# A change to a kernel

A Trainium2 kernel in Tile. Each change is traced through the code before it is run; then its result is given, and at the end why.

## The inputs

From the reference program:

~~~python
kernel_name = 'mk_cond_seq_d1_seqx_r2_4bd396'
~~~

The reference program's inputs, by name, type and shape:

~~~text
x: float32 [8, 1024, 512]
cond_1024: float32 [8, 512]
L0_cond_Wqkv: float32 [512, 1536]
L0_cond_Wproj: float32 [512, 512]
L0_cond_bproj: float32 [512]
L0_cond_W1: float32 [512, 2048]
L0_cond_b1: float32 [2048]
L0_cond_W2: float32 [2048, 512]
L0_cond_b2: float32 [512]
L0_cond_g1: float32 [512]
L0_cond_be1: float32 [512]
L0_cond_g2: float32 [512]
L0_cond_be2: float32 [512]
L0_cond_Wada: float32 [512, 3072]
L0_cond_bada: float32 [3072]
~~~

## The kernel

This version passes the check below. Parts that the changes do not touch are left out, as marked.

~~~python
from contextlib import ExitStack
import concourse.bass as bass
import concourse.tile as tile
from concourse import mybir
from concourse.bass import ts
from concourse.masks import make_causal_mask, make_identity
from concourse._compat import with_exitstack
F32 = mybir.dt.float32
BF16 = mybir.dt.bfloat16
AF = mybir.ActivationFunctionType
ALU = mybir.AluOpType
AX = mybir.AxisListType
# ... lines 13 to 36 left out
):
    nc = tc.nc
    B, T, D = x.shape
    HD = W1.shape[1]
    P = 128
    hd = D // H
    scale = float(hd) ** -0.5
    TB = 512
    NTT = TB // P
    NHALF = T // TB
    NC = D // P
# ... lines 48 to 50 left out
    NQ = HD // D
    HB = D // 2
# ... lines 53 to 57 left out
    xrp = ctx.enter_context(tc.tile_pool(name="xrp", bufs=2))
    pp = ctx.enter_context(tc.tile_pool(name="pp", bufs=1))
    rowp = ctx.enter_context(tc.tile_pool(name="rowp", bufs=1))
    tmp = ctx.enter_context(tc.tile_pool(name="tmp", bufs=2))
    small = ctx.enter_context(tc.tile_pool(name="small", bufs=2))
    kept = ctx.enter_context(tc.tile_pool(name="kept", bufs=1, space=bass.MemoryType.DRAM))
    ps_st = ctx.enter_context(tc.tile_pool(name="ps_st", bufs=1, space=PSUM))
    ps_po = ctx.enter_context(tc.tile_pool(name="ps_po", bufs=1, space=PSUM))
    ps_l = ctx.enter_context(tc.tile_pool(name="ps_l", bufs=1, space=PSUM))
    ctx.enter_context(tc.manual_schedule())
    blocks = [(b, h) for b in range(B) for h in range(NHALF)]
    NB = len(blocks)
    now = {"PE": 0.0, "DVE": 0.0, "ACT": 0.0, "POOL": 0.0, "SP": 0.0, "DMA": 0.0}
    written, left = {}, {}
    shape = [None]
    pool_spans = []
    NEVER = float("inf")
# ... lines 75 to 79 left out
    def due(reads=(), writes=()):
        t = 0.0
        for k in reads:
            t = max(t, written.get(k, 0.0))
        for k in writes:
            t = max(t, left.get(k, 0.0))
        return t
    def note(engine, ns, reads=(), writes=(), port=False):
        start = max(now[engine], due(reads, writes))
        if port:
            start = max([start] + [b for a, b in pool_spans if a <= start < b])
        end = start + ns
        now[engine] = end
        if engine == "POOL":
            pool_spans.append((start, end))
            del pool_spans[:-16]
        for k in reads:
            left[k] = max(left.get(k, 0.0), end + SYNC)
        for k in writes:
            written[k] = end + SYNC
        return end
    def note_dma(ns, reads=(), writes=(), after=0.0):
        begun = max(now["SP"], due(reads, ()), after)
        now["SP"] = begun + ISSUE
        now["DMA"] = max(begun + BEGIN, now["DMA"]) + ns
        for k in writes:
            written[k] = now["DMA"] + LAND
    def note_pe(ns, form, reads=(), writes=()):
        now["PE"] = max(now["PE"], due(reads, writes))
# ... lines 109 to 111 left out
        note("PE", ns, reads)
# ... lines 113 to 115 left out
    def note_act(ns, func, reads=(), writes=()):
        if func is not None and table[0] != func:
            table[0] = func
            ns += TABLE
        note("ACT", ns, reads, writes)
    def sooner(reads, writes, dve, act):
        t = due(reads, writes)
        return "DVE" if max(now["DVE"], t) + dve <= max(now["ACT"], t) + act else "ACT"
    margin = [1500]
    def either(out, a, b, op, reads, writes):
        n = 1
        for d in out.shape[1:]:
            n *= d
        on_dve, on_pool = 60 + 1.24 * n, 120 + 2.28 * n
        t = due(reads, writes)
        if max(now["DVE"], t) + on_dve + margin[0] < max(now["POOL"], t) + on_pool:
            nc.vector.tensor_tensor(out, a, b, op)
            note("DVE", on_dve, reads, writes, port=True)
        else:
            nc.gpsimd.tensor_tensor(out, a, b, op)
            note("POOL", on_pool, reads, writes)
    banks = [ps_l.tile([P, TB], F32, tag=f"l{i}", name=f"bank_{i}") for i in range(3)]
    live = [False] * len(banks)
    BANK = "a bank"
    def bank_at():
        free = [left.get(("l", i), 0.0) for i in range(3) if not live[i]]
        return min(free, default=NEVER)
    def lin_bank():
        i = min(
            (i for i in range(3) if not live[i]),
            key=lambda i: left.get(("l", i), 0.0),
        )
        live[i] = True
        return i
    def copy_out(dst, bank, src, writes=(), last=True):
        key = ("l", bank)
        if sooner([key], writes, 690, 585) == "DVE":
            nc.vector.tensor_copy(dst, src)
            note("DVE", 690, [key], writes)
        else:
            nc.scalar.copy(dst, src)
            note_act(585, None, [key], writes)
        live[bank] = not last
    def combine_out(out, bank, src, other, reads=(), writes=(), op=ALU.add, last=True):
        ready = due([("l", bank)], writes)
        if op is ALU.add and out is not other and max(now["DVE"], ready) > max(now["ACT"], ready) + 3500:
            nc.scalar.copy(out, src)
            note_act(585, None, [("l", bank)], writes)
            either(out, out, other, op, [*reads, *writes], writes)
        else:
            nc.vector.tensor_tensor(out, src, other, op)
            note("DVE", 690, [("l", bank), *reads], writes)
        live[bank] = not last
    def matmul(ps, lhsT, rhs, start, stop, reads=(), bank=None):
        for j in range(HPG):
            r = slice(j * hd, (j + 1) * hd)
            columns = lhsT[:, r] if len(lhsT.shape) == 2 else lhsT[:, j, :]
            nc.tensor.matmul(
                ps[r, :], columns, rhs, start=start, stop=stop, skip_group_check=True
# ... lines 175 to 178 left out
        note_pe(2 * COLUMN * n, "columns", reads, [] if bank is None else [("l", bank)])
    MM = 853
# ... lines 181 to 184 left out
    def quarter(w, i, kh, fh):
        r0, f0 = kh * HB, i * D + fh * HB
        if w is W2:
            r0, f0 = kh * (HD // 2) + i * HB, fh * HB
        return w[r0 : r0 + HB, f0 : f0 + HB].rearrange("(k p) n -> p k n", p=P)
    def mlp_steps(n):
        return [("u", n, i) for i in range(NQ)] + [("d", n, part) for part in range(4)]
    plan = {
        -1: [("mod", 0), ("mod", 1), ("sums", "k", 0), ("norm_columns_a",), ("at", 0)]
        + [("load_xa", 1), ("sums", "q", 0), ("k", 0), ("norm_a", 1), ("q", 0)]
        + [("sums", "v", 0), ("at", 1), ("v", 0)],
# ... lines 196 to 199 left out
    for w in range(1, NB):
        n = w - 1
        m = mlp_steps(n)
        even = blocks[n][1] == 0
        rows_a = [("rows", blocks[n][0], "a")] if even else []
        rows_m = [("rows", blocks[n][0], "m")] if even else []
        own = m[:1] + ([("load_xa", w + 2)] if w + 2 < NB else []) + m[1:3]
        own += [("norm_a", w + 2)] if w + 2 < NB else []
        if w == NB - 1:
            steps = late[:2] + rows_a + [("proj", n), ("mt", n)] + late[2:]
            steps += rows_m + own + m[3:5] + [("load_xr", w)]
            late = m[5:]
        else:
            steps = late + [("v", w)] + rows_a + [("proj", n), ("mt", n), ("k", w + 1)]
            if w > 3 and blocks[w][1]:
                steps = late[:-1] + rows_a + [("proj", n), ("mt", n)] + late[-1:] + [("k", w + 1)]
            if w == 2:
                steps = late + [("v", w), ("k", w + 1)] + rows_a + [("proj", n), ("mt", n)]
            if w == 1:
                steps = rows_a + [("k", w + 1), ("proj", n), ("mt", n)]
            early_v = [("v", w + 1)] if w > 2 and not blocks[w][1] else []
            steps += early_v + [("q", w + 1)] + rows_m + own
            at = [("at", w + 2)] if w + 2 < NB else []
            if blocks[w][1] == 0:
                steps += m[3:5] + [("load_xr", w)]
                late = m[5:6] + at + m[6:]
            else:
                steps += m[3:5] + [("load_xr", w)] + m[5:6] + at
                late = m[6:]
        plan[w] = steps
    n = NB - 1
# ... lines 231 to 240 stand in the diff
    AT = {"A11": (0, 0), "A12": (1, 0), "A22": (1, 1)}
    FULL = {"A11": (0, 0), "A12": (1, 0), "A21": (0, 1), "A22": (1, 1)}
    RAW = ((0, 0), (1, 0), (0, 1), (1, 1))
    GATES = {"a": (2, bproj), "m": (5, b2)}
    def raw_step(step):
        return step[0] in ("k", "q", "v") and step[1] == 0
    def pieces_of(step):
        kind = step[0]
        if kind == "mod":
            return [(Wada, step[1], kh, fh) for kh, fh in RAW]
        if kind == "gates":
# ... lines 252 to 258 stand in the diff
                (W2, i, *AT[a]) if a in AT else (W2, i, a)
                for a in DOWN_ORDER[step[2]]
                for i in range(NQ)
            ]
        if kind == "sums":
# ... lines 264 to 277 stand in the diff
    ring, used, taken = [], set(), [0]
    freed = {}
    def fetch():
        while len(ring) < len(order) and (len(ring) < RING or len(ring) - RING in used):
            i = len(ring)
            at = order[i]
            is_sum = isinstance(at[2], str)
            if is_sum and (id(at[0]), *at[1:]) not in kept_sums:
                return
            w = wp.tile([P, D], F32, tag="w", name=f"w_{i}")
            note_dma(680, [], [("w", i)], freed.get(i - RING, 0.0) + 300)
            if len(at) == 4:
                nc.sync.dma_start(w.rearrange("p (k n) -> p k n", n=HB), quarter(*at))
            elif is_sum:
                nc.sync.dma_start(w, kept_sums[id(at[0]), at[1], at[2]])
            else:
                nc.sync.dma_start(w, rows_of(*at))
            ring.append(w)
# ... lines 296 to 303 left out
    def release(*indices):
        used.update(indices)
# ... lines 306 to 308 left out
    def halves(i):
        return piece(i).rearrange("p (k n) -> p k n", n=HB)
    cond_sb = tmp.tile([P, TB], F32, tag="y", name="cond_sb")[:B, :]
    nc.sync.dma_start(cond_sb, cond)
    vecs = [(g1, NC), (be1, NC), (g2, NC), (be2, NC), (bproj, NC), (b2, NC), (b1, NF), (bada, NMOD)]
    n_rows = sum(n for _, n in vecs)
    rows = tmp.tile([P, TB], F32, tag="y", name="rows")[:n_rows, :P]
    at, r0 = [], 0
    for v, n in vecs:
        nc.scalar.dma_start(rows[r0 : r0 + n, :], v.rearrange("(c p) -> c p", p=P))
        at.append(r0)
        r0 += n
    O_G1, O_BE1, O_G2, O_BE2, O_BPROJ, O_B2, O_B1, O_BADA = at
    by_pe = {"a0", "a1", "m0", "m1", f"m{NB - 2}", f"m{NB - 1}"}
    Q = P // NTT
    def hat_tile(key):
        return tmp.tile([P, NTT, D], F32, tag="hat", name=f"hat_{key}", bufs=1)
    def load_x(n):
        b, h = blocks[n]
        rows = hat_tile(f"a{n}")
        written["hat free"] = NEVER
        for t in range(NTT):
# ... lines 331 to 335 left out
            note_dma(3600, [], [("x", f"a{n}")])
# ... lines 337 to 355 left out
    cond_act = tmp.tile([P, TB], F32, tag="top", name="cond_act", bufs=1)[:B, :]
# ... lines 357 to 370 left out
    def modulation(i):
        at = take(4)
# ... lines 373 to 375 left out
        part = {kf: halves(j) for kf, j in zip(RAW, at)}
        yield [("w", i) for i in at], [BANK]
        bank = lin_bank()
        pm = banks[bank][:, : NC * B].rearrange("p (c b) -> p c b", b=B)
        for c in range(NC):
            for k in range(NC):
                w = part[k // 2, c // 2][:, k % 2, ts(c % 2, P)]
                matmul(pm[:, c, :], w, condT[:, k, :], k == 0, k == NC - 1, [("w", i) for i in at], bank)
                note("PE", 90)
                yield [], []
        release(*at)
        combine_out(
# ... lines 388 to 390 left out
            cols[:, O_BADA + i * NC : O_BADA + (i + 1) * NC].unsqueeze(2).to_broadcast([P, NC, B]),
        )
    def half(i, size):
        return slice(i * size, (i + 1) * size)
    def spread(o):
        return cols[:, o : o + NC].unsqueeze(2).to_broadcast([P, NC, B])
    def norm_columns(name, shift_at, gain_at, o_g, o_b):
# ... lines 398 to 401 left out
        nc.vector.tensor_tensor(gain, one_plus, spread(o_g), ALU.mult)
        nc.vector.tensor_tensor(shift, one_plus, spread(o_b), ALU.mult)
# ... lines 404 to 406 left out
    gate_rows = {}
    kept_rows = {}
    def gates(kind):
        i, bias = GATES[kind]
        at = take(4)
# ... lines 412 to 414 left out
        part = {kf: halves(j) for kf, j in zip(RAW, at)}
        b_gate = tmp.tile([P, D], F32, tag="y", name=f"b_gate_{kind}")[:B, :]
        b_out = tmp.tile([P, D], F32, tag="y", name=f"b_out_{kind}")[:B, :]
        nc.sync.dma_start(b_gate, bada[i * D : (i + 1) * D].unsqueeze(0).to_broadcast([B, D]))
        nc.sync.dma_start(b_out, bias.unsqueeze(0).to_broadcast([B, D]))
        note_dma(200)
        note_dma(200)
        yield [("w", i) for i in at], [BANK]
        bank = lin_bank()
        ps = banks[bank][:B, :]
        for fh in range(2):
            for k in range(NC):
                if fh + k:
                    yield [], []
                nc.tensor.matmul(
                    ps[:, half(fh, HB)], condT[:, k, :], part[k // 2, fh][:, k % 2, :],
                    start=fh + k == 0, stop=k == NC - 1, skip_group_check=True,
                )
                note_pe(2 * COLUMN * HB, "columns", [], [("l", bank)])
        release(*at)
        combine_out(b_gate, bank, ps, b_gate)
        nc.vector.tensor_tensor(b_out, b_out, b_gate, ALU.mult)
        note("DVE", 700, [], [("gate", kind)], port=True)
        for name, row in ((f"g{kind}", b_gate), (f"gb{kind}", b_out)):
            kept_rows[name] = kept.tile([B, D], F32, tag=f"kept_{name}", name=f"kept_{name}")
            nc.sync.dma_start(kept_rows[name], row)
            note_dma(200, [("gate", kind)])
    def gate_broadcasts(b, kind):
        name = f"g{kind}"
        row = rowp.tile([P, D], F32, tag=f"row{name}", name=f"row_{name}_{b}")
        nc.sync.dma_start(row, kept_rows[name][b : b + 1, :].to_broadcast([P, D]))
        gate_rows[name] = row
        note_dma(900, [], [("row", name)])
    def bias_row(n, kind):
        b = blocks[n][0]
        row = rowp.tile([P, D], F32, tag="rowgb", name=f"row_gb{kind}_{n}")
        nc.sync.dma_start(row, kept_rows[f"gb{kind}"][b : b + 1, :].to_broadcast([P, D]))
        gate_rows[f"gb{kind}"] = row
        note_dma(900, ["rowgb free"], [("row", f"gb{kind}", n)])
    jobs = []
    def add_job(job, reads, first=False):
        at = sum(1 for other in jobs if other[2]) if first else len(jobs)
        jobs.insert(at, (job, reads, first))
    def run_jobs(everything=False):
        while jobs and (
            everything or (now["DVE"] <= now["PE"] and due(jobs[0][1]) <= now["PE"])
        ):
            jobs.pop(0)[0]()
    act_jobs = []
    def run_act_jobs(everything=False):
        while act_jobs and (
            everything or (min(now["ACT"], now["DVE"]) <= now["PE"] + 1500 and due(act_jobs[0][1]) <= now["PE"])
        ):
            act_jobs.pop(0)[0]()
    pool_jobs = []
    def run_pool_jobs(everything=False):
        while pool_jobs and (
            everything or (now["POOL"] <= now["PE"] and due(pool_jobs[0][1]) <= now["PE"])
        ):
            pool_jobs.pop(0)[0]()
    excursions = []
    alone = [True]
    def excursion(job, reads, first=False):
# ... lines 478 to 481 left out
    def run_excursions(limit=None):
        n = len(excursions) if limit is None else min(limit, len(excursions))
        for _ in range(n):
            excursions.pop(0)[0]()
    def hurry():
        while jobs and due(jobs[0][1]) <= now["PE"] + 500:
            jobs.pop(0)[0]()
        while act_jobs and due(act_jobs[0][1]) <= now["PE"] + 500:
            act_jobs.pop(0)[0]()
        while excursions and due(excursions[0][1]) <= now["PE"] + 500:
            excursions.pop(0)[0]()
    hats = {}
    def normalize(tiles, key, sources):
        for t in range(NTT):
            written["hat", key, t] = NEVER
        free = ["hat free"] if key[0] == "m" else []
# ... lines 498 to 500 left out
        def statistics(t):
            st = small.tile([P, nc.vector.BN_STATS_DIM], F32, tag="st", name=f"st_{key}_{t}")
            nc.vector.bn_stats(st, tiles[:, t, :])
            nc.vector.bn_aggr(mv[:, t, :], st)
            note("DVE", 850, [sources[t]], [("mv", key)])
# ... lines 506 to 513 left out
            for i in range(NTT):
                act_jobs.append((lambda i=i: apply_tile(i), [("rstd", key), *free]))
        def root():
# ... lines 517 to 519 left out
            nc.vector.scalar_tensor_tensor(offset, mv[:, :, 0], -1.0, rstd, ALU.mult, ALU.mult)
            note("DVE", 360, [("rstd", key)], [("rstd", key)], port=True)
        def power():
            nc.gpsimd.tensor_scalar(rstd, mv[:, :, 1], EPS, None, ALU.add)
            nc.gpsimd.tensor_tensor(rstd, rstd, minus_half, ALU.pow)
            nc.gpsimd.tensor_scalar(offset, mv[:, :, 0], -1.0, None, ALU.mult)
            nc.gpsimd.tensor_tensor(offset, offset, rstd, ALU.mult)
            note("POOL", 1500, [("mv", key)], [("rstd", key)])
        to = [None]
        def apply_tile(t):
# ... lines 530 to 532 left out
            reads, writes = [("rstd", key)], [("hat", key, t)]
            if (key == "a0" and t % 2) if alone[0] else sooner(reads, writes, 700, 800) == "DVE":
                nc.vector.tensor_scalar(
                    xh, xt, rstd[:, t : t + 1], offset[:, t : t + 1], ALU.mult, ALU.add
                )
                note("DVE", 700, reads, writes, port=True)
# ... lines 539 to 545 left out
    def normalize_tile(xt, key, t, source):
        mv = small.tile([P, 2], F32, tag="mv1", name=f"mv_{key}_{t}")
        rstd = small.tile([P, 1], F32, tag="rstd1", name=f"rstd_{key}_{t}")
        offset = small.tile([P, 1], F32, tag="offset1", name=f"offset_{key}_{t}")
        st = small.tile([P, nc.vector.BN_STATS_DIM], F32, tag="st", name=f"st_{key}_{t}")
        nc.vector.bn_stats(st, xt)
        nc.vector.bn_aggr(mv, st)
        note("DVE", 850, [source], [("mv", key, t)])
        nc.scalar.activation(rstd, mv[:, 1:2], AF.Sqrt, bias=eps)
        note_act(300, "sqrt", [("mv", key, t)], [("rstd", key, t)])
        written["hat", key, t] = NEVER
        def apply():
            nc.vector.reciprocal(rstd, rstd)
            nc.vector.scalar_tensor_tensor(offset, mv[:, 0:1], -1.0, rstd, ALU.mult, ALU.mult)
            note("DVE", 360, [("rstd", key, t)], [("rstd", key, t)], port=True)
# ... lines 561 to 563 left out
            note_act(800, None, [("rstd", key, t)], [("hat", key, t)])
        return apply
    def turn(key, rows, xm):
        small_blocks = xm.rearrange("p c n -> p (c n)")
        by_tile = small_blocks.rearrange("p (m h t i) -> p h m t i", m=NTT, h=NC, t=NTT)
        written["blocks", key] = NEVER
        def turn_tile(t):
            into = by_tile[:, :, :, t, :]
            nc.vector.transpose(into, rows[:, t, :].rearrange("p (h m i) -> p h m i", m=NTT, i=Q))
            done = [("blocks", key)] if t == NTT - 1 else []
            note("DVE", 620, [("hat", key, t)], done)
        for t in range(NTT):
            add_job(lambda t=t: turn_tile(t), [("hat", key, t)], key[0] == "m")
        yield [("blocks", key)], []
        held = kept.tile([P, NTT * D], F32, tag=f"held_{turns[0] % 2}", name=f"held_{key}")
        turns[0] += 1
        nc.sync.dma_start(held, small_blocks)
        note_dma(2600, [("blocks", key)], [("held", key)])
        yield [("held", key)], []
        for m in range(NTT):
            some = held[:, ts(m, D)].rearrange("(a i) d -> i a d", i=Q)
            nc.sync.dma_start(rows[ts(m, Q), :, :], some)
            note_dma(1250, [("held", key)], [("turned", key)])
        yield [("turned", key)], []
    HOLDING = 8000
    turns = [0]
    def modulated(key, gain, shift, b, guards):
        for t in ("B11", "B21", "B22", "T1", "T2", "T3", "T4"):
            written[key, t] = NEVER
        turned = key not in by_pe
        if turned:
            yield [*(("hat", key, t) for t in range(NTT)), *guards], []
# ... lines 596 to 603 stand in the diff
            "B11": xm[:, one, left_half],
            "B21": xm[:, two, left_half],
            "B22": xm[:, two, right_half],
            "T1": xm[:, one, right_half],
            "T2": sums[:, 0, :, :],
            "T3": sums[:, 1, :, :],
            "T4": sums[:, 2, :, :],
        }
        xm_of[key] = part
        at = {t: (key, t) for t in part}
        if turned:
            yield from turn(key, got, xm)
        for c in range(NC):
            if turned:
                if c:
                    yield [("turned", key)], []
                source, out = ("turned", key), xm[:, c, :].rearrange("p (a x) -> p a x", x=P)
                values = got[:, :, ts(c, P)]
                if key[0] == "m":
                    out = xm[:, c, :].rearrange("p (t a x) -> p t a x", t=2, a=NTT)
                    values = values.rearrange("p a (t x) -> p t a x", t=2)
            else:
                if c:
                    yield [("hat", key, 0)], [BANK]
                bank = lin_bank()
                source, out, values = ("l", bank), xm[:, c, :], banks[bank]
                for t in range(NTT):
                    if t:
                        yield [("hat", key, t)], []
                    nc.tensor.transpose(banks[bank][:, ts(t, P)], got[:, t, ts(c, P)], ident)
                    note_pe(TR, "whole", [("hat", key, t)], [("l", bank)])
            writes = [at["B11"], at["T1"]] if c < 2 else [at["B21"], at["B22"]]
            if sooner([source], writes, 770, 780) == "DVE":
                nc.vector.tensor_scalar(
                    out, values, gain[:, c, b : b + 1], shift[:, c, b : b + 1],
                    ALU.mult, ALU.add,
                )
                note("DVE", 770, [source], writes, port=turned)
# ... lines 642 to 649 left out
            if c == NC - 1 and key[0] == "a":
                written["hat free"] = 0.0
            if c == 1:
                nc.vector.tensor_tensor(part["T1"], part["T1"], part["B11"], ALU.subtract)
                note("DVE", 700, [at["B11"], at["T1"]], [at["T1"]], port=True)
        nc.vector.tensor_tensor(part["T2"], part["B22"], part["T1"], ALU.subtract)
        note("DVE", 700, [at["B22"], at["T1"]], [at["T2"]], port=True)
        for out, a, b in (("T3", "T2", "B11"), ("T4", "B21", "T2")):
            either(part[out], part[a], part[b], ALU.subtract, [at[a], at[b]], [at[out]])
    def accumulate(pairs, reads=(), close=True, uses=(), free=False):
        yield [*reads, *(("w", i) for i in uses[:1])], [BANK]
        bank = lin_bank()
        for i, (lhsT, rhs) in enumerate(pairs):
            if i:
                yield [], []
            landed = [("w", i) for i in uses[i : i + 1]]
            matmul(banks[bank], lhsT, rhs, i == 0, close and i == len(pairs) - 1, [*reads, *landed], bank)
            if free:
                freed[uses[i]] = now["PE"]
        return bank
    qTs, kTs, vs = {}, {}, {}
    projected, valued = set(), set()
# ... lines 672 to 678 stand in the diff
        nc.sync.dma_start(at, piece)
        note_dma(680, reads)
    def weight_sums(step, part):
        w, i = source_of(step)
        stage = act.tile([P, NC, TB], F32, tag="hT", name=f"sums_{step[0]}_{i}", bufs=NQ)
        got = {"A11": part[0, 0], "A12": part[1, 0], "A21": part[0, 1], "A22": part[1, 1]}
        for j, (out, a, b, op) in enumerate(SUMS):
            got[out] = stage[:, j, :].rearrange("p (k n) -> p k n", n=HB)
            nc.gpsimd.tensor_tensor(got[out], got[a], got[b], op)
            keys = [("sums", *step, x) for x in (a, b)]
            note("POOL", 1290, keys, [("sums", *step, out)])
            keep(w, i, out, stage[:, j, :], [("sums", *step, out)])
        return got
# ... lines 692 to 698 stand in the diff
            got = {}
            for j, kf in enumerate(RAW):
# ... lines 701 to 708 stand in the diff
                load(*todo.pop(0))
            w, i, got, ready = loaded.pop(0)
            if (w is W2, i) == (True, 0):
# ... lines 712 to 720 stand in the diff
            if not everything and (
                now["PE"] < prepared[0][1] or min(now["POOL"], now["DVE"]) > now["PE"]
            ):
                return
            try:
                prepared[0][1] = next(prepared[0][0])
            except StopIteration:
                prepared[0] = None
                written["prepared"] = 0.0
    summed = {}
    def sum_weights(step):
        at = take(4)
        part = {kf: halves(j) for kf, j in zip(RAW, at)}
        w = weight_sums(step, part)
# ... lines 735 to 741 stand in the diff
            at, w = summed.pop(step)
            at_of = {}
        else:
            at = take(len(ORDER))
            w = {}
            at_of = dict(zip(ORDER, at))
        def product(a, t, bank=None):
            start = bank is None
            reads = [(x, t)] + ([("sums", *step, a)] if raw and a[0] == "S" else [])
            reads += [("w", at_of[a])] if a in at_of else []
            for i in range(2):
                for k in range(2):
                    if i + k:
                        yield [], []
                    elif start:
                        yield reads, [BANK]
                        bank = lin_bank()
                    else:
                        yield reads, [("l", bank)]
                    if a in at_of and a not in w:
                        w[a] = halves(at_of[a])
                    first, second = w[a][:, k, :], xm_of[x][t][:, k, :]
                    lhsT, rhs = (second, first) if row else (first, second)
                    matmul(
                        banks[bank][:, ts(i, HB)], lhsT[:, ts(i, P)], rhs,
                        start and i + k == 0, k == 1, reads, bank,
                    )
            if a in at_of:
                release(at_of[a])
            return bank
        def blocks_of(bank):
# ... lines 773 to 778 stand in the diff
        copy_out(p1, a, blocks_of(a), [k1], last=False)
        before = tail_key[0]
# ... lines 781 to 787 stand in the diff
        u2 = partial("u2")
# ... lines 789 to 806 stand in the diff
            done()
        written[key] = NEVER
        tail_key[0] = key
        start(tail())
    def project_T(step, store, pool, tag, done):
        n = step[1]
        if tag == "kT" and n == 3:
            dst = act.tile([P, NC, TB], F32, tag="hT", name=f"{tag}_early_{n}", bufs=NQ)
            done = lambda: start(move_k(n))
        else:
            dst = pool.tile([P, NC, TB], F32, tag=tag, name=f"{tag}_{n}")
        store[n] = dst
        yield from strassen(
            step,
            f"a{n}",
            lambda f, t: dst[:, half(f, 2), half(t, HB)],
            (tag, n),
            False,
            done,
        )
    def project_v(step):
        n = step[1]
        early = n == 2
        if not early:
            yield [("free for v", n)], []
        def valued_now():
            valued.add(n)
            written["v done", n] = 0.0
            if early:
                start(move_v(n))
        if early:
            v = act.tile([P, NTT, D], F32, tag="hT", name=f"v_early_{n}", bufs=NQ)
        else:
            v = kvp.tile([P, NTT, D], F32, tag="v", name=f"v_{n}", bufs=2)
        vs[n] = v
        yield from strassen(
            step,
            f"a{n}",
            lambda f, t: v[:, half(t, 2), half(f, HB)],
# ... lines 846 to 849 left out
    def move_k(n):
        yield [("free for v", n - 1)], []
# ... lines 852 to 854 left out
        yield [("kT moved", n)], []
        kTs[n] = k
    def move_v(n):
        yield [("free for v", n)], []
        v = kvp.tile([P, NTT, D], F32, tag="v", name=f"v_{n}", bufs=2)
        nc.sync.dma_start(v, vs[n])
        written["v moved", n] = now["PE"] + LANDING
        yield [("v moved", n)], []
        vs[n] = v
    residual = {}
    y_count, y_keys = [0], {}
    def y_key(kind, new=False):
        if kind not in y_keys or new:
            y_keys[kind] = ("y", y_count[0] % 2)
            y_count[0] += 1
        return y_keys[kind]
# ... lines 871 to 877 stand in the diff
        tiles = [residual[n][:, t, :] for t in range(NTT)]
        last = n == NB - 1
        begun = []
        def begin(t):
            bank = yield from accumulate(
                [(attT[:, c, ts(t, P)], piece(at[c])) for c in range(NC - 1)], [("att", n)], False
            )
            begun.append(bank)
        for t, xt in enumerate(tiles):
            if pool_jobs and not last:
                pool_jobs.pop(0)[0]()
            if last:
                while len(begun) <= max(t, 1):
                    yield from begin(len(begun))
                bank = begun[t]
                yield [("att", n, t)], []
                matmul(
                    banks[bank], attT[:, NC - 1, ts(t, P)], piece(at[NC - 1]), False, True,
                    [("att", n, t)], bank,
                )
            else:
                bank = yield from accumulate(
                    [(attT[:, c, ts(t, P)], piece(at[c])) for c in range(NC)],
                    [("att", n)], uses=at, free=t == NTT - 1,
                )
            y = tmp.tile([P, D], F32, tag="y", name=f"y_{n}_{t}", bufs=2)
            ky = y_key("proj", True)
            combine_out(y, bank, banks[bank], gate_rows["ga"], [("row", "ga")], [ky], ALU.mult)
            if last:
                run_pool_jobs(True)
                nc.vector.tensor_tensor(xt, xt, y, ALU.add)
                note("DVE", 700, [ky, ("xr", n, t)], [("xr", n, t)], port=True)
                following = normalize_tile(xt, f"m{n}", t, ("xr", n, t))
# ... lines 911 to 913 left out
            else:
                add_to(xt, y, [ky], [("xr", n, t)])
        if last:
            pending()
        release(*at)
        run_pool_jobs(True)
        def next_row():
            yield ["rowgb free"], []
            bias_row(n, "m")
        written["row", "gbm", n] = NEVER
        start(next_row())
        if not last:
            normalize(residual[n], f"m{n}", [("xr", n, t) for t in range(NTT)])
    def up(step):
        _, n, q = step
# ... lines 929 to 936 left out
        def finished():
            if q == NQ - 1:
                written["m used", n] = 0.0
            excursion(gelu, [("h", n, q)], first=True)
        if (n, q) == (0, 0):
            yield ["prepared up"], []
        if (n, q) == (NB - 1, 0):
            yield [("down done", n - 1)], []
        written["g", n, q] = NEVER
        hT = act.tile([P, NC, TB], F32, tag="hT", name=f"hT_{n}_{q}", bufs=NQ)
        hTs[n, q] = hT
        yield from strassen(
            step,
            f"m{n}",
            lambda f, t: hT[:, half(f, 2), half(t, HB)],
# ... lines 952 to 956 left out
    def settle(n, f, t, y, ky):
        c = half(f, HB)
        gate = gate_rows["gm"][:, c].unsqueeze(1).to_broadcast([P, 2, HB])
        keys = [("xr", n, 2 * t), ("xr", n, 2 * t + 1)]
        add_to(y, gate, [("row", "gm")], [ky], ALU.mult)
        add_to(residual[n][:, half(t, 2), c], y, [ky], keys)
    unstored = {}
    def some_rows(of, n, t):
        b, h = blocks[n]
        rows = of[b, h * TB + 2 * t * P : h * TB + (2 * t + 2) * P, :]
        return rows.rearrange("(t p) d -> p t d", p=P)
    def store(n, t):
        unstored.setdefault(n, 2)
        def when_added():
            yield [("xr", n, 2 * t), ("xr", n, 2 * t + 1)], []
            nc.sync.dma_start(some_rows(out, n, t), residual[n][:, half(t, 2), :])
            note_dma(1500, [("xr", n, 2 * t), ("xr", n, 2 * t + 1)])
# ... lines 974 to 977 left out
    def load_xr(n):
        if n > 1:
            yield [("stored", n - 2)], []
        xr = xrp.tile([P, NTT, D], F32, tag="xr", name=f"xr_{n}")
        residual[n] = xr
        for t in range(2):
            nc.sync.dma_start(xr[:, half(t, 2), :], some_rows(x, n, t))
            note_dma(1500, [], [("xr", n, 2 * t), ("xr", n, 2 * t + 1)])
        if n > 0:
            yield [("xr", n - 1, t) for t in range(NTT)], []
        bias_row(n, "a")
        row = ("row", "gba", n)
        def add(t):
            add_to(xr[:, t, :], gate_rows["gba"], [row], [("xr", n, t)])
            if t == NTT - 1:
                written["rowgb free"] = due([("xr", n, i) for i in range(NTT)])
        for t in range(NTT):
            pool_jobs.append((lambda t=t: add(t), [("xr", n, t), row]))
        written["xr begun", n] = 0.0
    def down(n, part):
        left_half, right_half = slice(0, HB), slice(HB, TB)
        at = iter(take(NQ * len(DOWN_ORDER[part])))
        places = {
            "B11": (0, left_half), "B12": (0, right_half),
            "B21": (1, left_half), "B22": (1, right_half),
        }
        def combine(engine, out, a, b):
            for q in range(2):
                views = [hTs[n, 2 * places[o][0] + q][:, :, places[o][1]] for o in (out, a, b)]
                if engine is nc.vector:
                    engine.tensor_tensor(*views, ALU.subtract)
                    note("DVE", 1250, [(n, a), (n, b)], [(n, out)], port=True)
                else:
                    either(*views, ALU.subtract, [(n, a), (n, b)], [(n, out)])
        def product(operand):
# ... lines 1013 to 1015 left out
            for i in range(NQ):
                p = next(at)
                for k in range(2):
# ... lines 1019 to 1022 left out
                    for m in range(2):
                        if bank is None:
# ... lines 1025 to 1028 left out
                        matmul(
                            banks[bank][:, ts(m, HB)],
                            hT[:, ts(m, P)] if f"m{n}" in by_pe else hT[:, m],
                            halves(p)[:, k, :],
                            c + m == 0, c == 2 * NQ - 1, [*reads, ("w", p)], bank,
                        )
                release(p)
            return bank, banks[bank].rearrange("p (i n) -> p i n", n=HB)
        def last_product(u3, next_pieces):
            kh, tokens = places["B21"]
            c = half(1, HB)
            gate = gate_rows["gm"][:, c]
            xr = residual[n]
            b, h = blocks[n]
# ... lines 1043 to 1067 left out
        def stage(kind, tag, bufs=1):
            return tmp.tile([P, 2, HB], F32, tag=tag, name=f"{kind}_d_{n}", bufs=bufs)
        def key(kind):
            return {"u1": "p1", "u3": "p1", "u5": "u4", "u2": "u2"}.get(kind) or y_key(kind)
        got = partials
        if part == 0:
# ... lines 1074 to 1078 left out
            bank, ps = yield from product("B11")
            got["u1"] = stage("p1", "p1")
            copy_out(got["u1"], bank, ps, [key("u1")])
            bank, ps = yield from product("B12")
            got["u5"] = stage("p5", "u4")
            copy_out(got["u5"], bank, ps, [key("u5")])
        elif part == 1:
            bank, ps = yield from product("B22")
# ... lines 1087 to 1091 left out
            bank, ps = yield from product("B21")
# ... lines 1093 to 1097 left out
        elif part == 2:
            bank, ps = yield from product("B22")
            u2 = got["u2"] = stage("u2", "u2")
# ... lines 1101 to 1104 left out
        else:
            u2, u5 = got["u2"], got["u5"]
            bank, ps = yield from product("B11")
# ... lines 1108 to 1115 left out
            bank, ps = yield from product("B21")
# ... lines 1117 to 1125 left out
        kind = step[0]
# ... lines 1127 to 1185 left out
    def start(it):
        thread = [it, None]
        sides.append(thread)
        advance(thread)
    def wait_of(need):
        reads, writes = need
# ... lines 1192 to 1197 left out
    def linear_wait():
        return min((wait_of(thread[1]) for thread in threads()), default=NEVER)
    def work():
        if linear_wait() == NEVER:
# ... lines 1202 to 1205 left out
        if linear_wait() == NEVER:
            run_preparation(True)
        assert linear_wait() < NEVER
        before = spent[0]
        advance(min(threads(), key=lambda thread: wait_of(thread[1])))
# ... lines 1211 to 1227 left out
    def step_aside(reads, writes):
        while threads():
            if linear_wait() == NEVER:
                hurry()
            own, other = wait_of((reads, writes)), linear_wait()
# ... lines 1233 to 1296 left out
        reads = [("qT", n), ("kT", n - h + parts[0][1])]
# ... lines 1298 to 1309 left out
        for some in (range(HPG - 1), range(HPG - 1, HPG)):
# ... lines 1311 to 1379 left out
        for _ in range(4):
# ... lines 1381 to 1385 left out
    def maxima_rows():
        while rows_due:
# ... lines 1388 to 1398 left out
            row = tmp.tile([P, TB], BF16, tag="mrow", name=f"mrow_{n}_{g}")
# ... lines 1400 to 1406 left out
    def weights_T(n, g, parts):
        h = blocks[n][1]
        qT = qTs[n]
        reads = [("qT", n), ("kT", n)] + [("mrow", n, gg) for gg in {part[3] for part in parts}]
        step_aside(reads, ["st"])
        st = ps_st.tile([P, HPG, TB], F32, tag="st", name=f"st_{n}_{g}_{parts[0][0]}")
        for k, c0, w, gg in parts:
            row = m_rows[n, gg]
# ... lines 1415 to 1437 left out
        slot = free_p.pop(0)
# ... lines 1439 to 1458 left out
        reads = [("p", slot), ("v", n - h + parts[-1][0] // NTT)]
# ... lines 1460 to 1463 left out
        for k, c0, w, _ in parts:
# ... lines 1465 to 1476 left out
    def finish(n, g):
        run_jobs(True)
        acc, slot = totals.pop((n, g))
        more = unadded if (n, g) == first_end else []
        step_aside([("acc", n, g), *(("p", slot) for *_, slot in more)], [BANK])
        bank = lin_bank()
        terms = [(0, TB, acc, slot)] + [(c0, w, pT, slot) for parts, pT, slot in more for _, c0, w, _ in parts]
        for i, (c0, w, term, held) in enumerate(terms):
# ... lines 1485 to 1497 left out
        live[bank] = False
        nc.scalar.copy(top, outs.pop((n, g)))
        note_act(585, None, ["po"], ["top"])
        part = TB // 4
# ... lines 1502 to 1533 left out
    def add_weights(n, g, parts, pT, slot):
# ... lines 1535 to 1538 left out
        for _, c0, w, _ in parts:
            for j in range(HPG):
                into = acc[:, j, TB - w :]
                keys = [("p", slot)], [("acc", n, g), ("p", first)]
# ... lines 1543 to 1600 left out
    def close(n, g, parts, pT, slot, last):
        until(lambda: n - blocks[n][1] + parts[-1][0] // NTT in valued)
        own, other = [[part for part in parts if (part[3] == g) == of] for of in (True, False)]
# ... lines 1604 to 1649 left out
    for _ in range(len(TRIANGLE)):
# ... lines 1651 to 1682 left out
_OUTS = [((8, 1024, 512), "float32")]
def kernel(**inputs):
# ... lines 1685 to 1691 left out
    for name in _INS:
        a = _np.ascontiguousarray(inputs[name])
        arrays[f"in_{name}_dram"] = a
        args.append(
            nc.dram_tensor(
# ... lines 1697 to 1699 left out
    for i, (shape, dtype) in enumerate(_OUTS):
        dt = _mybir.dt.from_np(_np.dtype(dtype))
        args.append(nc.dram_tensor(f"out_{i}_dram", shape, dt, kind="ExternalOutput").ap())
# ... lines 1703 to 1705 left out
    got = tuple(r.results[0][f"out_{i}_dram"] for i in range(len(_OUTS)))
    return got[0]
~~~

## The check

Each version is built for the chip and then run in the instruction-level simulator with its race detector on. The run must end, and the outputs must be finite and agree with the reference within bounds. A version can fail by a data race, a semaphore race, a deadlock, NaN or inf, wrong values, a read of memory that it has not written, or a refusal by the build. The simulator fills memory that was never written with NaN and refuses most reads of bytes that still belong to an earlier tile. Tile gives a tile its slot at its first write; tiles of one tag take their slots in the order in which the code first writes them, while other ready work may be reordered; a deadlock over slots is found when the kernel is built. The race detector takes semaphore waits and drains, with what follows from them, as order. Queue order serves between TensorE's matmuls and transposes, except in the row-tile case below; on another engine it does not order a compute instruction's write after an earlier compute instruction's read, whatever the distance. It also counts as data races, when nothing orders them, two engines on one PSUM bank and 32-partition quadrant, reads included; two matmuls from different row tiles of one tiling mode into one bank and quadrant; and two Pool instructions in which different Q7 cores both read or both write the same 16 partitions, the cores being counted from each operand's start partition. A wait on an engine's compute instruction covers its earlier compute instructions. Most reads of SBUF or PSUM bytes last written under another tensor's name are refused, padding included.

## Change 1, to the kernel above

~~~diff
--- before.py
+++ after.py
@@ -231,10 +231,14 @@
     plan[NB] = late[:-1] + [("beside", late[-1]), ("proj", n), ("mt", n)] + mlp_steps(n)
     kept_sums = {}
     column_source = {"k": (Wqkv, 1), "q": (Wqkv, 0), "v": (Wqkv, 2)}
+    def by_quarters(n):
+        return 0 < n < NB - 1
     def source_of(step):
         kind = step[0]
         if kind == "u":
             return W1, step[-1]
+        if kind == "proj":
+            return Wproj, 0
         return column_source[kind]
     ORDER = ("A11", "A12", "S2", "S1", "S3", "S4", "A22")
     DOWN_ORDER = (("A11", "S1"), ("S4", "A12"), ("S2",), ("S3", "A22"))
@@ -252,7 +256,7 @@
             return [(Wada, GATES[step[1]][0], kh, fh) for kh, fh in RAW]
         if kind == "beside":
             return pieces_of(step[1])
-        if kind == "proj":
+        if kind == "proj" and not by_quarters(step[1]):
             return [(Wproj, 0, k) for k in range(NC)]
         if kind == "d":
             return [
@@ -264,14 +268,13 @@
             return [(*source_of(step[1:]), kh, fh) for kh, fh in RAW]
         if raw_step(step):
             return []
-        if kind in ("k", "q", "v", "u"):
+        if kind in ("k", "q", "v", "u", "proj"):
             w, i = source_of(step)
             return [(w, i, *AT[a]) if a in AT else (w, i, a) for a in ORDER]
         return []
     order = [at for w in range(-1, NB + 1) for step in plan[w] for at in pieces_of(step)]
     costs = {"at": 16 * TR, "mt": 16 * TR, "gates": 4 * MM, "mod": 32 * TR}
-    costs.update({kind: 16 * MM for kind in ("proj",)})
-    costs.update({kind: 14 * MM for kind in ("k", "q", "v", "u")})
+    costs.update({kind: 14 * MM for kind in ("k", "q", "v", "u", "proj")})
     def planned_time(w):
         parts = sum(8 * MM * len(DOWN_ORDER[step[2]]) for step in plan[w] if step[0] == "d")
         return parts + sum(costs.get(step[0], 0) for step in plan[w])
@@ -596,8 +599,11 @@
         else:
             yield [("hat", key, 0), *guards], [BANK]
         got = hats.pop(key)
-        xm = act.tile([P, NC, TB], F32, tag="xm", name=f"xm_{key}")
-        sums = act.tile([P, 3, 2, HB], F32, tag="t", name=f"t_{key}")
+        if key in m_tiles:
+            xm, sums = m_tiles.pop(key)
+        else:
+            xm = act.tile([P, NC, TB], F32, tag="xm", name=f"xm_{key}")
+            sums = act.tile([P, 3, 2, HB], F32, tag="t", name=f"t_{key}")
         one, two = slice(0, 2), slice(2, 4)
         left_half, right_half = slice(0, HB), slice(HB, TB)
         part = {
@@ -672,7 +678,7 @@
     xm_of, hTs, hidden = {}, {}, set()
     SUMS = (("S1", "A21", "A22", ALU.add), ("S2", "S1", "A11", ALU.subtract),
             ("S3", "A11", "A21", ALU.subtract), ("S4", "A12", "S2", ALU.subtract))
-    LABEL = {id(Wqkv): "qkv", id(W1): "up", id(W2): "down"}
+    LABEL = {id(Wqkv): "qkv", id(W1): "up", id(W2): "down", id(Wproj): "proj"}
     def keep(w, i, a, piece, reads):
         at = kept.tile([P, D], F32, tag=f"kept_{LABEL[id(w)]}_{i}_{a}", name=f"kept_{LABEL[id(w)]}_{i}_{a}")
         kept_sums[id(w), i, a] = at
@@ -692,7 +698,7 @@
     IN_PLACE = (("A22", "A21", "A22", ALU.add, "S1"), ("A21", "A11", "A21", ALU.subtract, "S3"),
                 ("A11", "A22", "A11", ALU.subtract, "S2"), ("A12", "A12", "A11", ALU.subtract, "S4"))
     def preparation():
-        todo = [(w, i) for w in (W1, W2) for i in range(NQ)]
+        todo = [(W1, i) for i in range(NQ)] + [(W2, i) for i in range(NQ)] + [(Wproj, 0)]
         loaded = []
         def load(w, i):
             stage = act.tile([P, NC, TB], F32, tag="hT", name=f"prep_{LABEL[id(w)]}_{i}", bufs=NQ)
@@ -701,8 +707,8 @@
                 a = next(a for a in ("A11", "A12", "A21", "A22") if FULL[a] == kf)
                 got[a] = stage[:, j, :]
                 nc.sync.dma_start(got[a].rearrange("p (k n) -> p k n", n=HB), quarter(w, i, *kf))
-                note_dma(680, [], [("prep", w is W2, i, a)])
-            loaded.append((w, i, got, due([("prep", w is W2, i, a) for a in got])))
+                note_dma(680, [], [("prep", LABEL[id(w)], i, a)])
+            loaded.append((w, i, got, due([("prep", LABEL[id(w)], i, a) for a in got])))
         load(*todo.pop(0))
         while loaded:
             if todo:
@@ -712,9 +718,9 @@
                 written["prepared up"] = 0.0
             for out, a, b, op, name in IN_PLACE:
                 yield ready
-                keys = [("prep", w is W2, i, a), ("prep", w is W2, i, b)]
-                either(got[out], got[a], got[b], op, keys, [("prep", w is W2, i, out)])
-                keep(w, i, name, got[out], [("prep", w is W2, i, out)])
+                keys = [("prep", LABEL[id(w)], i, a), ("prep", LABEL[id(w)], i, b)]
+                either(got[out], got[a], got[b], op, keys, [("prep", LABEL[id(w)], i, out)])
+                keep(w, i, name, got[out], [("prep", LABEL[id(w)], i, out)])
     prepared = [None]
     def run_preparation(everything=False):
         while prepared[0] is not None:
@@ -735,7 +741,7 @@
         w.update({a: part[kf] for a, kf in AT.items()})
         summed[step] = at, w
     tail_key = [None]
-    def strassen(step, x, dest, target, row, done):
+    def strassen(step, x, dest, target, row, done, settled=None):
         name = "_".join(map(str, step))
         raw = raw_step(step)
         if raw:
@@ -773,6 +779,13 @@
             return banks[bank].rearrange("p (i n) -> p i n", n=HB)
         def partial(kind):
             return tmp.tile([P, 2, HB], F32, tag=kind, name=f"{kind}_{name}", bufs=1)
+        def deliver(f, t, bank, other=None, reads=(), last=True):
+            if settled is not None:
+                settled(f, t, bank, blocks_of(bank), other, reads, last)
+            elif other is None:
+                copy_out(dest(f, t), bank, blocks_of(bank), [target], last)
+            else:
+                combine_out(dest(f, t), bank, blocks_of(bank), other, reads, [target], last=last)
         k1, k2, k4 = "p1", "u2", "u4"
         a = yield from product("A11", "B11")
         p1 = partial("p1")
@@ -781,7 +794,7 @@
         early = written.get(before, 0.0) == NEVER
         if early:
             a = yield from product("A12", "B21", a)
-            copy_out(dest(0, 0), a, blocks_of(a), [target])
+            deliver(0, 0, a)
         b = yield from product("S2", "T2")
         if written.get(before, 0.0) == NEVER:
             yield [before], []
@@ -789,18 +802,18 @@
         combine_out(u2, b, blocks_of(b), p1, [k1], [k2])
         if not early:
             a = yield from product("A12", "B21", a)
-            copy_out(dest(0, 0), a, blocks_of(a), [target])
+            deliver(0, 0, a)
         c = yield from product("S1", "T1")
         u4 = partial("u4")
         combine_out(u4, c, blocks_of(c), u2, [k2], [k4], last=False)
         d = yield from product("S3", "T3")
-        combine_out(dest(1, 1), d, blocks_of(d), u4, [k4], [target], last=False)
+        deliver(1, 1, d, u4, [k4], False)
         key = ("tail", *step)
         def tail():
             yield from product("S4", "B22", c)
-            combine_out(dest(0, 1), c, blocks_of(c), u2, [k2], [target])
+            deliver(0, 1, c, u2, [k2])
             yield from product("A22", "T4", d)
-            combine_out(dest(1, 0), d, blocks_of(d), u2, [k2], [target])
+            deliver(1, 0, d, u2, [k2])
             if raw:
                 release(*at)
             written[key] = 0.0
@@ -871,7 +884,68 @@
     LANDING = 10000
     def add_to(xt, other, reads, writes, op=ALU.add):
         either(xt, xt, other, op, [*reads, *writes], writes)
+    m_tiles = {}
+    def project_quarters(n):
+        key = f"p{n}"
+        for t in range(NTT):
+            written["hat", f"m{n}", t] = NEVER
+        written["row", "gbm", n] = NEVER
+        yield [("attended", n), ("xr begun", n)], []
+        attT = qTs[n]
+        one, two = slice(0, 2), slice(2, 4)
+        left_half, right_half = slice(0, HB), slice(HB, TB)
+        part = {
+            "B11": attT[:, one, left_half],
+            "B12": attT[:, one, right_half],
+            "B21": attT[:, two, left_half],
+            "B22": attT[:, two, right_half],
+        }
+        xm_of[key] = part
+        at = {t: (key, t) for t in ("B11", "B12", "B21", "B22", "T1", "T2", "T3", "T4")}
+        for t in part:
+            written[at[t]] = written.get(("att", n), 0.0)
+        for t in ("T1", "T2", "T3", "T4"):
+            written[at[t]] = NEVER
+        def sums_of():
+            yield [("v done", n + 1)], []
+            xm = act.tile([P, NC, TB], F32, tag="xm", name=f"xm_m{n}")
+            sums = act.tile([P, 3, 2, HB], F32, tag="t", name=f"t_m{n}")
+            m_tiles[f"m{n}"] = xm, sums
+            part["T1"] = xm[:, one, left_half]
+            part.update({f"T{i + 2}": sums[:, i, :, :] for i in range(3)})
+            for out, a, b in (("T1", "B12", "B11"), ("T2", "B22", "T1")):
+                nc.vector.tensor_tensor(part[out], part[a], part[b], ALU.subtract)
+                note("DVE", 700, [at[a], at[b]], [at[out]], port=True)
+            for out, a, b in (("T3", "T2", "B11"), ("T4", "B21", "T2")):
+                either(part[out], part[a], part[b], ALU.subtract, [at[a], at[b]], [at[out]])
+        start(sums_of())
+        def settled(f, t, bank, ps, other, reads, last):
+            for _ in range(2):
+                if pool_jobs:
+                    pool_jobs.pop(0)[0]()
+            c = half(f, HB)
+            gate = gate_rows["ga"][:, c].unsqueeze(1).to_broadcast([P, 2, HB])
+            y = tmp.tile([P, 2, HB], F32, tag="y", name=f"y_{n}_{f}_{t}", bufs=2)
+            ky = y_key("proj", True)
+            if other is None:
+                combine_out(y, bank, ps, gate, [("row", "ga")], [ky], ALU.mult, last=last)
+            else:
+                combine_out(y, bank, ps, other, reads, [ky], last=last)
+                add_to(y, gate, [("row", "ga")], [ky], ALU.mult)
+            keys = [("xr", n, 2 * t), ("xr", n, 2 * t + 1)]
+            add_to(residual[n][:, half(t, 2), c], y, [ky], keys)
+        def next_row():
+            yield ["rowgb free"], []
+            bias_row(n, "m")
+        def done():
+            run_pool_jobs(True)
+            start(next_row())
+            normalize(residual[n], f"m{n}", [("xr", n, t) for t in range(NTT)])
+        yield from strassen(("proj", n), key, None, None, True, done, settled)
     def project_out(n):
+        if by_quarters(n):
+            yield from project_quarters(n)
+            return
         at = take(NC)
         yield [("attended", n), ("xr begun", n)], []
         attT = qTs[n]
~~~

### Trace

1. The hunks in diff order.
 - Hunk 1: adds `by_quarters(n)`, true for 1..14 when NB = 16 (8 × 2 from the output shape), and maps "proj" to `(Wproj, 0)`.
 - Hunks 2 and 3: `pieces_of` gives 7 ORDER pieces for proj 1..14 instead of 4 row slabs, and the cost table moves to 14·MM.
 - Hunk 4: `modulated` reuses `m_tiles` for tags "xm" and "t".
 - Hunks 5 to 8: LABEL gains "proj", `preparation` gains `(Wproj, 0)` as a ninth stage in tag "hT", and the time keys use LABEL.
 - Hunks 9 to 11: `strassen` gains `settled`, and `deliver` replaces the direct copies.
 - Hunk 12: adds `project_quarters`, which reads `qTs[n]`, writes "xm", "t" and "y", and updates `residual[n]`.

2. Are the weight pieces in range? `quarter(Wproj, 0, kh, fh)` takes `r0 = kh * HB` and `f0 = fh * HB`, with HB = 256 and D = 512. Rows 0..511 and columns 0..511 are covered, and `"(k p) n -> p k n"` gives [128, 2, 256]. The sums are [128, 512] in DRAM under `kept_proj_0_S1` and so on, which are distinct tags. `fetch` looks them up by `id(Wproj), 0, "S1"`, the triple `keep` stores. The load therefore reads only what a store has been emitted for.

3. Does IN_PLACE give the right sums? S1 = A21+A22, then S3 = A11−A21, then S2 = S1−A11, then S4 = A12−S2. Each needs operands still intact: A21 is overwritten only after S1 is made, and A11 only after S3. This is the same list for W1, and Wproj has W1's quarter layout. The values hold.

4. Is the recombination right for a row-major result? Step `("proj", n)` passes `row=True`, so `lhsT, rhs = second, first`. The stationary slice is 128 tokens of attT and rhs is [128, 256] of weight; `banks[bank][:, ts(i, HB)]` puts token tile i in the first or second 256 columns. `blocks_of` views it as [P, 2, 256].
 In `settled`, `half(t, 2)` picks token tiles 0–1 or 2–3 and `half(f, HB)` the features. This is the mapping `project_v` uses: `v[:, half(t, 2), half(f, HB)]`.

5. Are the token-side sums the same as in `modulated`? There T1 sits in the right half of rows one, and B11 is subtracted from it, so T1 = B12−B11. Here T1 = B12−B11, T2 = B22−T1, T3 = T2−B11, T4 = B21−T2. They match. attT [P, NC, TB] has features in chunks on axis 1, so `one`/`two` split the contraction as Wproj's kh does. All operands are F32 in SBUF, so Pool is legal for T3 and T4.

6. Does applying the gate per block give the same residual? For (0,0), `combine_out(..., ALU.mult)` multiplies PSUM by a broadcast gate; one PSUM input and one SBUF input is legal. For the others, y = bank + u, then `add_to(y, gate, ..., ALU.mult)`. The sum is complete before it is gated, so the product is right. Banks c and d carry on accumulating after `last=False`: y holds a snapshot in its own "y" tile, and the tail adds `u2` to the longer sum. The tile is 2 × 256 × 4 = 2048 bytes, the size of the older y [P, 512].

7. May the bias additions be out of step with these? `settled` pops two pool jobs per call, four calls. Trip 1 runs two, trip 2 the other two, and `done` drains the rest. `add` and the new `add_to` both add to residual, so their order does not change the sum beyond rounding. Tile orders them by access. `next_row` waits for "rowgb free", set by the last `add`.

8. Is T1's place in xm safe? Bytes of `xm[:, one, left_half]` become B11 of m{n} later. `modulated` for m{n} waits for `("hat", key, t)`, set NEVER at the start of `project_quarters` and again in `normalize`, which runs only from `done`. `done` comes at the end of the tail, after T4's products. So every read of T1..T4 is emitted before the overwrite, and Tile puts the waits. The names are the same tile objects, so no read under another tile's name arises.

9. Could the earlier allocation of "xm" starve? Its slot should come from a{n+1}, whose last reader is v(n+1). `yield [("v done", n + 1)], []` stands first. Trip n = 1: plan[2] runs `late + [("v", 2), ("k", 3)]`, then proj 1. Middle, w = 9: `early_v` in plan[8] put v 9 before proj 8. Last, w = 15: v 15 is in plan[14]. No plan places v(n+1) after proj n. The line setting "v done" to NEVER is left out; `written["v done", n] = 0.0` in `valued_now` has sense only with one. `product` also waits for T1 through NEVER keys.

10. Does `qTs[n]` survive? The reads now extend into the tail. `mt n` follows and waits for hats from `done`, and Tile hands a slot on only after its tile's last reader. The same holds for `row_ga`, rewritten before the next even n.

11. Does the ninth "hT" stage jam? The tag has NQ slots, with hT_0_0..3 needing four. `load` for Wproj is issued when W2's last stage is popped, while that stage still occupies a slot; both load and keep go on `nc.sync`. If three hT_0 tiles were already taken, the Wproj load would wait on a slot whose release needs keep DMAs queued behind it, a cycle.
 Up 0,0 waits for "prepared up", set when W2 stage 0 starts, so the overlap existed for W2 and is now one stage longer. Which slot is taken first depends on modelled times and on waits for "prepared", in lines left out. Nothing printed forces the jam: preparation also advances whenever DVE or Pool is idle against PE, and three ups take about 36 µs.

12. Does `fetch` jam on the new names? It returns when a sum is not kept yet, but proj 1's pieces come after all of block 0's down pieces in plan[2], so nothing earlier is blocked behind them. Proj 0 keeps row slabs.

13. Weighing: values, shapes and lifetimes all close. The riskiest new access is T1's write into the xm slot, closed by `yield [("v done", n + 1)], []` and the hat keys. The leading remaining danger is a build-time slot deadlock around the Wproj stage of step 11, possible only on unseen timing. The forecast is that the version passes.

Verdict before the run: it passes the check (chance of passing: 70 in 100).

### Result

The version deadlocked.

~~~text
DeadlockException: Deadlock detected!
Tile u2_proj_4_12401 (needed by I-12402, InstTensorTensor from kernel.py::166) is waiting for a slot of tag 'u2' of pool 'tmp' (bufs=1); all of that tag's slots are held by u2_d_3_12333.
If the tiles on a line above must be live at the same time, raise bufs= for their tag or give some of them another tag.
  line 1777, in kernel: with _tile.TileContext(nc) as tc:
~~~

## Trying a fix

The message says `u2_proj_4` needs the only slot of tag "u2" while `u2_d_3` holds it. For w = 5, n is 4 and `late` is d1, at 6, d2, d3 of block 3. The branch `w > 3 and blocks[w][1]` emits `late[:-1]`, proj 4, mt 4, then `late[-1:]`. Part 2 fills `got["u2"]`; part 3 still reads it, along with `u5` in tag "u4". Hunk 3's `by_quarters` and `project_quarters` made proj a `strassen` user of "p1", "u2" and "u4", which row slabs never were. The new u2 waits for a read emitted after it. At w = 15, `late[:2]` splits d2 from d3 of block 13 around proj 14 likewise. All down parts must precede quartered proj; ordering needs no extra SBUF.

~~~diff
--- before.py
+++ after.py
@@ -207,5 +207,5 @@
         own += [("norm_a", w + 2)] if w + 2 < NB else []
         if w == NB - 1:
-            steps = late[:2] + rows_a + [("proj", n), ("mt", n)] + late[2:]
+            steps = late + rows_a + [("proj", n), ("mt", n)]
             steps += rows_m + own + m[3:5] + [("load_xr", w)]
             late = m[5:]
@@ -213,5 +213,5 @@
             steps = late + [("v", w)] + rows_a + [("proj", n), ("mt", n), ("k", w + 1)]
             if w > 3 and blocks[w][1]:
-                steps = late[:-1] + rows_a + [("proj", n), ("mt", n)] + late[-1:] + [("k", w + 1)]
+                steps = late + rows_a + [("proj", n), ("mt", n), ("k", w + 1)]
             if w == 2:
                 steps = late + [("v", w), ("k", w + 1)] + rows_a + [("proj", n), ("mt", n)]
~~~

Every down part now precedes the next proj from 1 to 14, as the even trips already had it, so no "p1", "u2" or "u4" tile of down spans a quartered proj. `order` is built from the same plan, so the ring follows. v(n+1) still precedes proj n. No space is added. Remaining risks are unseen scheduling waits, since d3 no longer fills the gap after mt, and a later fault that this deadlock hid. Passing is the likelier outcome. Chance of passing: 77 in 100.

The patched version passed the check.

The run confirms both plan edits together; no run tested the w = 15 edit alone, and the patched version was not run on a chip. The patch cures the fault and gives up only down 3 as work after mt on odd w from 5 to 15. "Hunk 3's `by_quarters`" is wrong: hunk 1 defines it and hunk 2 applies it to proj's pieces. "All down parts must precede quartered proj" overstates: separate slots for proj's partials would also part the tiles. The lines in which parts 2 and 3 of `down` write and read `u2` are left out. The printed code shows only that part 2 takes the tile from `stage` and that part 3 takes it back from `got`; that it is still held at proj 4 is what the message reports.

## Why change 1 failed

The deciding rule is that, in an order fixed by `tc.manual_schedule()` as here, a one-slot tag cannot serve a second tile while the first still has readers that wait behind that tile's write in the plan. It follows from `bufs=1` in `partial` and in `stage` and from that fixed order, and the build's message bears it out. Before the change, proj's printed tiles took none of the tags p1, u2 and u4, so running it between two down parts was harmless.

On a chip. The build stops while the instructions are being ordered, so no program exists and nothing reaches a chip.

The trace in hindsight. The place no step visited is the set of `tmp` tags p1, u2 and u4 that proj newly takes from `strassen`. Step 1 lists "xm", "t", "y" and "hT" only, and step 13 then says "values, shapes and lifetimes all close".

Step 9 came within a line of it: it ran w = 9 but looked only at v. Applying `late[:-1]` and `late[-1:]` there puts down 3 of block 7 after proj 8.

Step 12 checked only proj 1, where all down parts do come first, and that does not carry over to even n from 4.

Three smaller slips did not decide the result. Step 1 miscounts the hunks: the `strassen` edits are hunks 9 to 12, and `project_quarters` is hunk 13. In step 6 only bank d's snapshot goes to a "y" tile; bank c's goes to `u4`, one of the missed tags. Step 9 calls v(n+1) the last reader of a{n+1}, but for even n from 4 `steps += early_v + [("q", w + 1)]` puts q(n+1) after it, though still before proj n.

Step 11's suspected jam over "hT" was not the fault: the patched version keeps the ninth stage and builds.

To carry over. When a step is moved onto a shared routine, list every tag that routine writes with its number of slots, and check in each branch of the plan whether the tiles that other steps have written and have yet to read for the last time leave it a slot. With one slot, and an order fixed by `tc.manual_schedule()` as here, the step must not fall between another step's write and last read of that tag if that read waits behind the step's own write.
